# A change to a kernel

A Trainium2 kernel in Tile. Each change is traced through the code before it is run; then its result is given, and at the end why.

## The inputs

From the reference program:

~~~python
kernel_name = 'mk_perceiver_d2_seqx_r4_81c5ff'
~~~

The reference program's inputs, by name, type and shape:

~~~text
x: float32 [16, 64, 256]
ctx_1024: float32 [16, 1601, 256]
mask_BxS2_if0: int32 [16, 1601]
L0_xattn_Wk: float32 [256, 256]
L0_xattn_bk: float32 [256]
L0_xattn_Wv: float32 [256, 256]
L0_xattn_bv: float32 [256]
L0_xattn_Wq: float32 [256, 256]
L0_xattn_bq: float32 [256]
L0_xattn_Woff: float32 [80, 256]
L0_xattn_boff: float32 [80]
L0_xattn_Wo: float32 [256, 256]
L0_xattn_bo: float32 [256]
L0_attn_Wq: float32 [256, 256]
L0_attn_bq: float32 [256]
L0_attn_Wk: float32 [256, 256]
L0_attn_bk: float32 [256]
L0_attn_Wv: float32 [256, 256]
L0_attn_bv: float32 [256]
L0_attn_Wo: float32 [256, 256]
L0_attn_bo: float32 [256]
L0_attn_layerscale: float32 [256]
L0_ffn_router_scale: float32 [256]
L0_ffn_router_w: float32 [256, 8]
L0_ffn_gating_w: float32 [8, 2, 512, 256]
L0_ffn_linear_w: float32 [8, 512, 256]
L0_ffn_per_expert_scale: float32 [8]
L1_xattn_Wq: float32 [256, 1024]
L1_xattn_Wk: float32 [256, 1024]
L1_xattn_Wv: float32 [256, 1024]
L1_xattn_Wk_ip: float32 [256, 1024]
L1_xattn_Wv_ip: float32 [256, 1024]
L1_xattn_Wo: float32 [1024, 256]
L1_xattn_bo: float32 [256]
L1_attn_in_proj_w: float32 [512, 256]
L1_attn_conv_w: float32 [256, 4]
L1_attn_conv_b: float32 [256]
L1_attn_x_proj_w: float32 [33, 256]
L1_attn_A_log: float32 [256, 16]
L1_attn_D_param: float32 [256]
L1_attn_out_proj_w: float32 [256, 256]
L1_ffn_router_w: float32 [32, 256]
L1_ffn_router_bias: float32 [32]
L1_ffn_gate_w: float32 [32, 128, 256]
L1_ffn_up_w: float32 [32, 128, 256]
L1_ffn_down_w: float32 [32, 256, 128]
L1_ffn_sgate_w: float32 [512, 256]
L1_ffn_sup_w: float32 [512, 256]
L1_ffn_sdown_w: float32 [256, 512]
~~~

## The kernel

This version passes the check below. Parts that the changes do not touch are left out, as marked.

~~~python
import math
from contextlib import ExitStack
import concourse.bass as bass
import concourse.tile as tile
from concourse import mybir
from concourse._compat import with_exitstack
from concourse.masks import make_identity
F32 = mybir.dt.float32
I32 = mybir.dt.int32
AF = mybir.ActivationFunctionType
ALU = mybir.AluOpType
AX = mybir.AxisListType
PSUM = bass.MemoryType.PSUM
DRAM = bass.MemoryType.DRAM
P = 128
B, S, D = 16, 64, 256
M = 1601
KC = D // P
H0, NK, HD0 = 16, 5, 16
NS = H0 * NK
LEFT = -NK // 2
HU = 4
RP = 2
E0, HID0, TOP0 = 8, 512, 2
H1, HD1, INNER, TEXT = 16, 64, 1024, 77
IMG = M - TEXT
NHP = H1 // 2
CM = IMG // P
CR = IMG - CM * P
NCH = CM + 1
NB = NCH // 4
NST, NCONV = 16, 4
E1, HID1, TOP1, HS1 = 32, 128, 4, 512
NPAIR = B * S // P
NG = 4
TG = NPAIR // NG
TOK = TG * P
LN_EPS = 1e-5
BIAS_A = [("bkv", 512), ("bq", 256), ("boff", NS), ("bo", 256), ("abqkv", 768), ("abo", 256),
          ("als", 256), ("pes", E0), ("xbo", 256)]
@with_exitstack
def perceiver_kernel(ctx: ExitStack, tc: tile.TileContext, a: dict, out: bass.AP):
    nc = tc.nc
    def mk(pool, shape, tag, dtype=F32, bufs=None):
        return pool.tile(list(shape), dtype, tag=tag, name=tag, bufs=bufs)
    const = ctx.enter_context(tc.tile_pool(name="const", bufs=1))
    small = ctx.enter_context(tc.tile_pool(name="small", bufs=3))
    dram = ctx.enter_context(tc.tile_pool(name="dram", bufs=1, space=DRAM))
    ident = mk(const, [P, P], "ident")
    make_identity(nc, ident)
    x4 = mk(const, [P, NPAIR, D], "x4")
    def copy(i, o, x):
        if i % 2:
            nc.scalar.copy(o, x)
        else:
            nc.vector.tensor_copy(o, x)
    def mm(o, pairs):
        for i, (l, r) in enumerate(pairs):
            nc.tensor.matmul(o, lhsT=l, rhs=r, start=i == 0, stop=i == len(pairs) - 1)
    def layer_norm(pairs, tag):
        n = len(pairs)
        mv = mk(small, [P, n, 2], f"mv{n}")
        for i, (x, _) in enumerate(pairs):
            st = mk(small, [P, 6], "bst", bufs=4)
            nc.vector.bn_stats(st, x)
# ... lines 66 to 70 left out
        nc.vector.reciprocal(rs, sd)
        for i, (x, o) in enumerate(pairs):
            nc.vector.tensor_scalar(o, x, mv[:, i, 0:1], rs[:, i : i + 1], ALU.subtract, ALU.mult)
    def ranks(pool, l, n, tri, k, tag):
# ... lines 75 to 86 left out
    def softmax_rows(l, n, tag):
        mx = mk(small, [P, 1], f"smx{tag}")
        nc.vector.tensor_reduce(mx, l, AX.X, ALU.max, negate=True)
        p = mk(small, [P, n], f"smp{tag}")
        sm = mk(small, [P, 1], f"sms{tag}")
        nc.scalar.activation(p, l, AF.Exp, bias=mx, accum_out=sm)
        nc.vector.reciprocal(sm, sm)
        nc.vector.tensor_scalar(p, p, sm, None, ALU.mult)
        return p
    def lower(pool, n, tag):
        t = mk(pool, [P, n, n], tag)
        nc.gpsimd.memset(t, 1.0)
        nc.gpsimd.affine_select(out=t, in_=t, pattern=[[1, n], [-1, n]], compare_op=ALU.is_gt,
                                fill=0.0, base=0, channel_multiplier=0)
        return t
    kp = "(k p) n -> p k n"
    psc = ctx.enter_context(tc.tile_pool(name="psc", bufs=4, space=PSUM))
    pmm = ctx.enter_context(tc.tile_pool(name="pmm", bufs=4, space=PSUM))
    def bank():
        return mk(pmm, [P, 512], "mm")
    def big():
        return mk(psc, [P, 512], "st")
    def transposes(blocks, ncol=P):
        rows = blocks[0].shape[0]
        t = bank().rearrange("p (i n) -> p i n", n=P)
        for i, b in enumerate(blocks):
            nc.tensor.transpose(t[:ncol, i, :rows], b, ident[:rows, :rows])
        return t
    def load(pool, tag, src, shape, bufs=None):
        t = mk(pool, shape, tag, bufs=bufs)
        nc.sync.dma_start(out=t, in_=src)
        return t
    def normed(tiles, tag, pool):
        xn = mk(pool, [P, len(tiles), D], tag + "n", bufs=1)
        layer_norm([(x4[:, j, :], xn[:, i, :]) for i, j in enumerate(tiles)], tag)
        return xn
    def turned(xn, n, tag, pool):
        xt = mk(pool, [P, KC, n * P], tag + "t", bufs=1)
        for i in range(0, n, 2):
            m = min(2, n - i)
            tp = transposes([xn[:, i + t, k * P : (k + 1) * P] for k in range(KC) for t in range(m)])
            nc.scalar.copy(
                xt[:, :, i * P : (i + m) * P].rearrange("p k (t n) -> p k t n", n=P),
                tp[:, : KC * m, :].rearrange("p (k t) n -> p k t n", t=m),
            )
        return xt
    def biases(pool, tag, names, src):
        at, i0, o = 0, None, {}
        for name, n in BIAS_A:
            if name in names:
                i0 = at if i0 is None else i0
                o[name] = (at - i0, n)
                i1 = at + n
            at += n
        t = mk(pool, [P, i1 - i0], tag, bufs=1)
        nc.sync.dma_start(out=t, in_=src[i0:i1].unsqueeze(0).to_broadcast([P, i1 - i0]))
        return {k: t[:, a0 : a0 + n] for k, (a0, n) in o.items()}
    def run(z, n=1):
        for _ in range(n):
            next(z, None)
    def drain(z):
        for _ in z:
            pass
    def chain(gens):
        for z in gens:
            yield from z() if callable(z) else z
    att = []
    for t in range(TG):
        z = mk(const, [P, P], f"att{t}")
        nc.gpsimd.memset(z, 0.0)
        att.append(z)
    qbds = [mk(const, [P, NHP, 2, 2, S], f"qbd{i}") for i in range(2)]
    pts = [mk(const, [P, NCH, P], f"pt{i}") for i in range(2)]
    tri0 = lower(const, E0, "tri0")
    rws = mk(const, [P, KC, E0], "rws")
    rsc = mk(const, [P, KC], "rsc")
    sx = ctx.enter_context(ExitStack())
    xw = sx.enter_context(tc.tile_pool(name="xw", bufs=1))
    tables = [mk(dram, [H0 * M, 4 * HD0], f"tab{j}") for j in range(NPAIR)]
    ktd = mk(dram, [B, P, NHP, TEXT], "ktd")
    vtd = mk(dram, [B * TEXT, INNER], "vtd")
    cvs = {}
    sgp = ExitStack()
    tc.swap_default_side()
    gp = sgp.enter_context(tc.tile_pool(name="gp", bufs=2))
    tc.swap_default_side()
    skv = ExitStack()
    kvp = skv.enter_context(tc.tile_pool(name="kvp", bufs=2))
    wkv = load(kvp, "wkv", a["wkvT"].rearrange(kp, p=P), [P, KC, 512], 1)
    nc.scalar.dma_start(out=x4, in_=a["x"].rearrange("(t p) d -> p t d", p=P))
    mi = mk(gp, [B, M], "g", I32, bufs=4)
    nc.scalar.dma_start(out=mi, in_=a["mask"])
    bias = biases(gp, "brow", ("bkv", "bq", "boff"), a["bias_a"])
    wq = load(kvp, "wq", a["wqT"].rearrange(kp, p=P), [P, KC, D], 1)
    woff = load(kvp, "woff", a["woffT"].rearrange(kp, p=P), [P, KC, NS], 1)
    bqc = load(kvp, "bqc", a["bq"].rearrange("(k p) -> p k", p=P), [P, KC], 1)
    qp = mk(gp, [P, NPAIR, D], "qp", bufs=1)
    wt = mk(gp, [P, NPAIR, NS, 2], "wt", bufs=1)
    ix = mk(gp, [P, NPAIR, NS], "ix", I32, bufs=1)
    qb = mk(gp, [P, NPAIR, H0], "qb", bufs=1)
    mk1 = lambda n, tag, dt=F32: mk(kvp, [P, n], tag, dt, bufs=1)
    ones = mk(kvp, [B, S], "ones", bufs=1)
    nc.gpsimd.memset(ones, 1.0)
    qi, hi = mk1(NS, "qi", I32), mk1(NS, "hi", I32)
    for j in range(2):
        r = slice(j * S, (j + 1) * S)
        nc.gpsimd.iota(qi[r].rearrange("p (h k) -> p h k", h=H0), [[0, H0], [1, NK]], base=LEFT, channel_multiplier=1)
        nc.gpsimd.iota(hi[r].rearrange("p (h k) -> p h k", h=H0), [[M, H0], [0, NK]], base=j * M * H0, channel_multiplier=0)
    lt, sgn, la, nla, il, zl = (mk1(NPAIR, n) for n in ("lt", "sgn", "la", "nla", "il", "zl"))
    qref, hbase = mk1(NS, "qref"), mk1(NS, "hbase")
    def lengths():
        mf = mk(gp, [B, M], "g", bufs=4)
        nc.vector.tensor_copy(mf, mi)
        ln = mk(kvp, [B, 1], "ln", bufs=1)
        nc.vector.tensor_reduce(ln, mf, AX.X, ALU.add)
        nc.vector.tensor_scalar(ln, ln, -1.0, float(M - 1), ALU.mult, ALU.add)
        dg = mk(kvp, [B, B], "dg", bufs=1)
        nc.vector.tensor_scalar(dg, ident[:B, :B], ln, None, ALU.mult)
        nc.vector.tensor_copy(qref, qi)
        nc.vector.tensor_copy(hbase, hi)
        yield
        pl = bank()
        dge = dg.rearrange("p (j two) -> p two j", two=2)
        for j in range(2):
            nc.tensor.matmul(pl[j * S : (j + 1) * S, :NPAIR], lhsT=ones, rhs=dge[:, j, :], start=True, stop=True)
        nc.vector.tensor_copy(lt, pl[:, :NPAIR])
        nc.vector.tensor_scalar(sgn, lt, 0.0, -2.0, ALU.is_lt, ALU.mult)
        nc.vector.tensor_scalar(sgn, sgn, 1.0, None, ALU.add)
        nc.vector.tensor_tensor(la, lt, sgn, ALU.mult)
        nc.vector.tensor_scalar(nla, la, -1.0, None, ALU.mult)
        nc.vector.reciprocal(il, la)
        nc.vector.tensor_scalar(zl, il, 0.0, None, ALU.mult)
        yield
    def samples(g):
        t0 = g * TG
        xn = normed(range(t0, t0 + TG), "s", kvp)
        yield
        xt = turned(xn, TG, "s", kvp)
        yield
        for t in range(TG):
            pq = bank()
            mm(pq[:, :D], [(xt[:, k, t * P : (t + 1) * P], wq[:, k, :]) for k in range(KC)])
            nc.vector.tensor_tensor(qp[:, t0 + t, :], pq[:, :D], bias["bq"], ALU.add)
        qt = mk(kvp, [P, KC, TOK], "qt", bufs=1)
        for e in range(KC):
            pq = bank()
            mm(pq[:, :TOK], [(wq[:, k, e * P : (e + 1) * P], xt[:, k, :]) for k in range(KC)])
            nc.vector.tensor_scalar(qt[:, e, :], pq[:, :TOK], bqc[:, e : e + 1], None, ALU.add)
        yield
        x_ = mk(kvp, [P, TG, NS], "x_", bufs=1)
        u = mk(kvp, [P, TG, NS], "u_", bufs=1)
        ui = mk(kvp, [P, TG, NS], "ui", I32, bufs=1)
        for t in range(TG):
            j = t0 + t
            c = slice(j, j + 1)
            po = bank()
            mm(po[:, :NS], [(qt[:, e, t * P : (t + 1) * P], woff[:, e, :]) for e in range(KC)])
            xs, us = x_[:, t, :], u[:, t, :]
            nc.vector.tensor_tensor(xs, po[:, :NS], bias["boff"], ALU.add)
            nc.vector.tensor_tensor(xs, xs, qref, ALU.add)
            nc.vector.tensor_scalar(xs, xs, sgn[:, c], None, ALU.mult)
            nc.vector.tensor_scalar(ui[:, t, :], xs, il[:, c], None, ALU.mult)
            nc.vector.tensor_copy(us, ui[:, t, :])
            nc.vector.scalar_tensor_tensor(xs, us, nla[:, c], xs, ALU.mult, ALU.add)
            nc.vector.tensor_scalar(us, xs, 0.0, la[:, c], ALU.is_lt, ALU.mult)
            nc.vector.tensor_tensor(xs, xs, us, ALU.add)
            nc.vector.tensor_scalar(xs, xs, sgn[:, c], 1.0 / (M - 1), ALU.mult, ALU.mult)
        nc.vector.tensor_scalar(x_, x_, 2.0, -1.0, ALU.mult, ALU.add)
        nc.vector.tensor_scalar(x_, x_, 1.0, float(M), ALU.add, ALU.mult)
        nc.vector.tensor_scalar(x_, x_, -1.0, 0.5, ALU.add, ALU.mult)
        f0 = mk(kvp, [P, TG, NS], "f0", bufs=1)
        nc.vector.tensor_copy(ui, x_)
        nc.vector.tensor_copy(f0, ui)
        nc.vector.tensor_tensor(u, f0, x_, ALU.is_gt)
        nc.vector.tensor_tensor(f0, f0, u, ALU.subtract)
        nc.vector.tensor_scalar(f0, f0, 0.0, float(M - 2), ALU.max, ALU.min)
        nc.vector.tensor_tensor(x_, x_, f0, ALU.subtract)
        wg_ = wt[:, t0 : t0 + TG]
        for c in range(2):
            if c:
                nc.vector.tensor_scalar(x_, x_, -1.0, None, ALU.add)
            nc.vector.tensor_scalar(u, x_, -1.0, 1.0, ALU.mult, ALU.add)
            nc.vector.scalar_tensor_tensor(u, x_, 1.0, u, ALU.add, ALU.min)
            nc.vector.tensor_scalar(wg_[:, :, :, c], u, 0.0, None, ALU.max)
        for t in range(TG):
            j = t0 + t
            nc.vector.tensor_scalar(wt[:, j], wt[:, j], zl[:, j : j + 1], None, ALU.add)
            nc.vector.tensor_tensor(f0[:, t, :], f0[:, t, :], hbase, ALU.add)
        nc.vector.tensor_scalar(ix[:, t0 : t0 + TG, :], f0, float(2 * HD0), None, ALU.mult)
        for t in range(TG):
            y = mk(gp, [P, D], "pr", bufs=1)
            nc.vector.tensor_tensor(
                y.rearrange("p (h d) -> p h d", d=HD0), qp[:, t0 + t, :].rearrange("p (h d) -> p h d", d=HD0),
                bias["bkv"].rearrange("p (h e) -> p h e", h=H0)[:, :, :HD0], ALU.mult,
            )
            nc.vector.tensor_reduce(qb[:, t0 + t, :], y.rearrange("p (h d) -> p h d", d=HD0), AX.X, ALU.add)
        yield
    def keys_values():
        held = None
        def project(b, m0, w, r, cxt):
            tab = tables[b // 2].rearrange("n e -> (n e)").rearrange("(b h m e) -> b h m e", b=2, h=H0, e=2 * HD0)
            kv = mk(kvp, [P, H0, RP, 2 * HD0], "kv", bufs=2)
            for i in range(r):
                pk = big()
                mm(pk[:w], [(cxt[:, k * r + i, :w], wkv[:, k, :]) for k in range(KC)])
                nc.scalar.copy(kv[:w, :, i, :], pk[:w].rearrange("p (h e) -> p h e", h=H0))
            nc.scalar.dma_start(
                out=tab[b % 2, :, m0 : m0 + w * r, :].rearrange("h (p r) e -> p h (r e)", r=r),
                in_=kv[:w, :, :r, :].rearrange("p h r e -> p h (r e)"),
            )
        for b in range(B):
            for m0 in range(0, M, RP * P):
                w = min(P, M - m0)
                r = RP if w == P else 1
                cx = mk(kvp, [P, RP, D], "cx", bufs=3)
                nc.sync.dma_start(
                    out=cx[:w, :r, :], in_=a["ctx"][b, m0 : m0 + w * r, :].rearrange("(p r) d -> p r d", r=r)
                )
                tp = transposes([cx[:w, i, k * P : (k + 1) * P] for k in range(KC) for i in range(r)])
                cxt = mk(kvp, [P, KC * RP, P], "cxt")
                nc.scalar.copy(cxt[:, : KC * r, :w], tp[:, : KC * r, :w])
                if held:
                    project(*held)
                held = (b, m0, w, r, cxt)
                yield
        project(*held)
        yield
    units = [(j, h0) for j in range(NPAIR) for h0 in range(0, H0, HU)]
    gts = {}
    def gather(i):
        j, h0 = units[i]
        gt = gts[i] = mk(gp, [P, HU, NK * 2, 2 * HD0], "g", bufs=4)
        gf = gt.rearrange("p h j e -> p (h j e)")
        for s in range(HU * NK):
            nc.gpsimd.indirect_dma_start(
                out=gf[:, s * 4 * HD0 : (s + 1) * 4 * HD0],
                out_offset=None,
                in_=tables[j],
                in_offset=bass.IndirectOffsetOnAxis(ap=ix[:, j, h0 * NK + s : h0 * NK + s + 1], axis=1),
            )
    def attend(i):
        j, h0 = units[i]
        if j not in cvs:
            cvs[j] = mk(const, [P, D], "cv", bufs=4)
        cv = cvs[j]
        n = HU * NK
        hs = slice(h0, h0 + HU)
        gt = gts.pop(i)
        w = wt[:, j, h0 * NK : h0 * NK + n, :].rearrange("p (h k) c -> p h (k c)", k=NK)
        q = qp[:, j, h0 * HD0 : (h0 + HU) * HD0].rearrange("p (h d) -> p h d", d=HD0)
        sh = [P, HU, 2 * NK, HD0]
        pr = mk(gp, sh, "pr", bufs=1)
        nc.vector.tensor_tensor(pr, gt[:, :, :, :HD0], q.unsqueeze(2).to_broadcast(sh), ALU.mult)
        s2 = mk(gp, [P, HU, 2 * NK], "s2")
        nc.vector.tensor_reduce(s2, pr, AX.X, ALU.add)
# ... lines 342 to 347 left out
        nc.vector.tensor_tensor(sc, sc, mx.unsqueeze(2).to_broadcast([P, HU, NK]), ALU.subtract)
        nc.scalar.activation(sc, sc, AF.Exp, scale=0.5 / math.sqrt(HD0))
        yield
        nc.vector.tensor_reduce(mx, sc, AX.X, ALU.add)
# ... lines 352 to 355 left out
            s2.rearrange("p h (k c) -> p h k c", c=2),
            w.rearrange("p h (k c) -> p h k c", c=2),
            sc.unsqueeze(3).to_broadcast([P, HU, NK, 2]),
            ALU.mult,
        )
        nc.vector.tensor_tensor(pr, gt[:, :, :, HD0:], s2.unsqueeze(3).to_broadcast(sh), ALU.mult)
        c4 = cv[:, h0 * HD0 : (h0 + HU) * HD0].rearrange("p (h d) -> p h d", d=HD0)
        nc.vector.tensor_reduce(c4, pr.rearrange("p h j d -> p h d j"), AX.X, ALU.add)
        nc.vector.tensor_reduce(mx, s2, AX.X, ALU.add)
        vb = mk(gp, [P, HU, HD0], "vb")
        nc.vector.tensor_tensor(
            vb, bias["bkv"].rearrange("p (h e) -> p h e", h=H0)[:, h0 : h0 + HU, HD0:],
            mx.unsqueeze(2).to_broadcast([P, HU, HD0]), ALU.mult,
        )
        nc.vector.tensor_tensor(c4, c4, vb, ALU.add)
        if i + 4 < len(units):
            gather(i + 4)
        yield
    def texts(tp_):
        rows = B * TEXT
        nt = (rows + P - 1) // P
        tx = mk(tp_, [P, nt, D], "tx")
        for b in range(B):
            r = b * TEXT
            while r < (b + 1) * TEXT:
                e = min((b + 1) * TEXT, (r // P + 1) * P)
                nc.gpsimd.dma_start(
                    out=tx[r % P : r % P + e - r, r // P, :], in_=a["ctx"][b, r - b * TEXT : e - b * TEXT, :]
                )
                r = e
        wvt = load(tp_, "wvt", a["xwv"].rearrange(kp, p=P), [P, KC, INNER])
        wks = [load(tp_, "kts", a["xwkT"][h * 512 : (h + 1) * 512, :].rearrange("(c p) d -> p c d", p=P), [P, 4, D], 2)
               for h in range(2)]
        wkt = mk(tp_, [P, KC, INNER], "wkt")
        tt = mk(tp_, [P, KC, rows], "tt")
        yield
        for h in range(2):
            for k in range(KC):
                tp = transposes([wks[h][:, c, k * P : (k + 1) * P] for c in range(4)])
                nc.scalar.copy(wkt[:, k, h * 512 : (h + 1) * 512], tp.rearrange("p i n -> p (i n)"))
            yield
        for c in range(nt):
            w = min(P, rows - c * P)
            tp = transposes([tx[:w, c, k * P : (k + 1) * P] for k in range(KC)])
            nc.scalar.copy(tt[:, :, c * P : c * P + w], tp[:, :KC, :w])
            if c % 2:
                yield
        n4 = 4 * TEXT
        for q in range(B // 4):
            for hp in range(NHP):
                if hp % 4 == 0:
                    kt = mk(tp_, [P, 4, n4], "kts", bufs=2)
                pk = bank()
                mm(pk[:, :n4], [(wkt[:, k, hp * P : (hp + 1) * P], tt[:, k, q * n4 : (q + 1) * n4]) for k in range(KC)])
                nc.scalar.copy(kt[:, hp % 4, :], pk[:, :n4])
                if hp % 4 == 3:
                    for i in range(4):
                        nc.sync.dma_start(out=ktd[q * 4 + i, :, hp - 3 : hp + 1, :], in_=kt[:, :, i * TEXT : (i + 1) * TEXT])
                if hp % 2:
                    yield
        for c in range(nt):
            w = min(P, rows - c * P)
            v = mk(tp_, [P, INNER], "vtw", bufs=2)
            for h in range(2):
                pv = bank()
                mm(pv[:w], [(tt[:, k, c * P : c * P + w], wvt[:, k, h * 512 : (h + 1) * 512]) for k in range(KC)])
                nc.scalar.copy(v[:w, h * 512 : (h + 1) * 512], pv[:w])
            nc.sync.dma_start(out=vtd[c * P : c * P + w, :], in_=v[:w])
            yield
    def middle(g, lp):
        tiles = range(g * TG, (g + 1) * TG)
        xg = x4[:, g * TG : (g + 1) * TG, :]
        def wload(src, shape):
            return load(lp, "w", src, shape, 4)
        bs = biases(lp, "lbias", ("bo", "abqkv", "abo", "als", "pes"), a["bias_a"])
        wo = wload(a["woT"].rearrange(kp, p=P), [P, KC, D])
        aw2 = [wload(a["awqkvT"].rearrange(kp, p=P)[:, :, c0 : c0 + n], [P, KC, n]) for c0, n in ((0, 2 * D), (2 * D, D))]
        awo = wload(a["awoT"].rearrange(kp, p=P), [P, KC, D])
        cts = []
        for t in range(TG):
            cv = cvs.pop(g * TG + t)
            tp = transposes([cv[:, k * P : (k + 1) * P] for k in range(KC)])
            ct = mk(lp, [P, KC, P], "ct")
            nc.scalar.copy(ct, tp[:, :KC, :])
            cts.append(ct)
        yield
        for t in range(TG):
            po = bank()
            mm(po[:, :D], [(cts[t][:, k, :], wo[:, k, :]) for k in range(KC)])
            xs = xg[:, t, :]
            nc.vector.tensor_tensor(xs, xs, bs["bo"], ALU.add)
            nc.vector.tensor_tensor(xs, po[:, :D], xs, ALU.add)
        xn = normed(tiles, "x", lp)
        yield
        xt = turned(xn, TG, "x", lp)
        yield
        qkv = mk(lp, [P, TG, 3 * D], "qkv", bufs=1)
        for t in range(TG):
            cols = slice(t * P, (t + 1) * P)
            for i, (c0, n) in enumerate(((0, 2 * D), (2 * D, D))):
                pq = bank()
                mm(pq[:, :n], [(xt[:, k, cols], aw2[i][:, k, :]) for k in range(KC)])
                nc.vector.tensor_tensor(qkv[:, t, c0 : c0 + n], pq[:, :n], bs["abqkv"][:, c0 : c0 + n], ALU.add)
            yield
# ... lines 460 to 463 left out
        for t in range(TG):
            tp = transposes([qk[2 * t + i][:, k * P : (k + 1) * P] for i in range(2) for k in range(KC)])
            qkt = mk(lp, [P, 4, P], "qkt")
            nc.scalar.copy(qkt, tp)
            qkts.append(qkt)
        yield
        for t in range(TG):
            ps = bank()
            mm(ps[:, :P], [(qkts[t][:, 2 + k, :], qkts[t][:, k, :]) for k in range(KC)])
            for j in range(2):
                r = slice(j * S, (j + 1) * S)
# ... lines 475 to 479 left out
        for t in range(TG):
# ... lines 481 to 487 left out
            ot = mk(lp, [P, KC, P], "ct")
            nc.scalar.copy(ot.rearrange("p k n -> p (k n)"), pv[:, : KC * P])
            ots.append(ot)
        yield
        for t in range(TG):
            pp = bank()
            mm(pp[:, :D], [(ots[t][:, e, :], awo[:, e, :]) for e in range(KC)])
            y = mk(lp, [P, D], "y")
            nc.vector.tensor_tensor(y, pp[:, :D], bs["abo"], ALU.add)
            nc.vector.tensor_tensor(y, y, bs["als"], ALU.mult)
            nc.vector.tensor_tensor(xg[:, t, :], xg[:, t, :], y, ALU.add)
        xn = normed(tiles, "x", lp)
        yield
        xt = turned(xn, TG, "x", lp)
        ss = mk(lp, [P, TG], "ss")
        for t in range(TG):
            y = mk(lp, [P, D], "y")
            nc.scalar.activation(y, xn[:, t, :], AF.Square, accum_out=ss[:, t : t + 1])
        nc.vector.tensor_scalar(ss, ss, 1.0 / D, 1e-6, ALU.mult, ALU.add)
        nc.scalar.activation(ss, ss, AF.Sqrt)
# ... lines 508 to 510 left out
        for t in range(TG):
            pr = bank()
            mm(pr[:, :E0], [(xt[:, k, t * P : (t + 1) * P], rws[:, k, :]) for k in range(KC)])
            l = mk(lp, [P, E0], "lg")
            nc.vector.tensor_scalar(l, pr[:, :E0], ss[:, t : t + 1], 1.0 / math.sqrt(D), ALU.mult, ALU.mult)
# ... lines 516 to 527 left out
        nh = HID0 // 2
        held = None
        def second(e, act, lin):
            po = bank().rearrange("p (t d) -> p t d", t=TG)
            for t in range(TG):
                mm(po[:, t, :], [(act[:, c, t * P : (t + 1) * P], lin[:, c, :]) for c in range(HID0 // P)])
                nc.vector.scalar_tensor_tensor(
                    xg[:, t, :], po[:, t, :], cw[:, t, e : e + 1], xg[:, t, :], ALU.mult, ALU.add
                )
# ... lines 537 to 558 left out
    class Cross:
        def __init__(self, xc):
            self.xc = xc
            self.n = 0
            self.cn, self.ctx, self.kt, self.vt, self.ptt = {}, {}, {}, {}, {}
            self.qf, self.yt, self.w, self.ot, self.os = {}, {}, {}, {}, {}
            self.xn, self.pe = {}, {}
        def loads(self, b):
            if b >= B:
                return
            cn = self.cn[b] = mk(self.xc, [P, NCH, D + 1], "cn", bufs=2)
            nc.gpsimd.memset(cn[:, :, D:], 1.0)
            nc.sync.dma_start(
                out=cn[:, :CM, :D], in_=a["ctx"][b, TEXT : TEXT + CM * P, :].rearrange("(p c) d -> p c d", c=CM)
            )
            nc.sync.dma_start(out=cn[:CR, CM, :D], in_=a["ctx"][b, TEXT + CM * P :, :])
        def text_loads(self, b):
            if b >= B:
                return
            self.kt[b] = load(self.xp, "kt", ktd[b], [P, NHP, TEXT], 1)
            vt = self.vt[b] = mk(self.xp, [P, INNER], "vt", bufs=2)
            nc.sync.dma_start(out=vt[:TEXT], in_=vtd[b * TEXT : (b + 1) * TEXT, :])
        def weights(self, b, h):
            if b < B:
                self.w[b, h] = load(xw, "wk", a["xwkiT"][h * 512 : (h + 1) * 512, :].rearrange("(c p) d -> p c d", p=P), [P, 4, D], 2)
        def turn(self, b):
# ... lines 585 to 589 left out
            for k in range(KC):
# ... lines 591 to 599 left out
                nc.scalar.copy(ct[:, k, IMG:], ct[:, k, : NCH * P - IMG])
        def queries(self, t, part):
            if t >= NPAIR:
                return
# ... lines 604 to 635 left out
        def text_turn(self, b, h):
            if b >= B:
                return
            if h == 0:
                self.ptt[b] = mk(self.xp, [P, NHP, P], "ptt", bufs=2)
            pe = self.pe.pop((b, h))
            tp = transposes([pe[:, i, :] for i in range(4)], TEXT)
            nc.scalar.copy(self.ptt[b][:TEXT, h * 4 : h * 4 + 4, :], tp[:TEXT])
        def fold(self, n):
            if n >= B * NHP:
                return
            b, hp = divmod(n, NHP)
            w = self.w[b, hp // 4]
            rhs = qbds[b // 2 % 2][:, hp, b % 2].rearrange("p h q -> p (h q)")
            pf = bank()
            for k in range(KC):
                nc.tensor.matmul(pf[:, k * P : (k + 1) * P], lhsT=w[:, hp % 4, k * P : (k + 1) * P], rhs=rhs,
                                 start=True, stop=True)
            qf = self.qf[n] = mk(self.xp, [P, KC, P], "qf", bufs=2)
            nc.scalar.copy(qf.rearrange("p c n -> p (c n)"), pf[:, : KC * P])
        def out(self, n):
# ... lines 657 to 669 left out
            nc.scalar.copy(self.yt[t][:, hp, bb, :], py[:, :S])
        def project(self, t):
            if t < 0:
                return
            yt = self.yt.pop(t)
            po = bank()
            for q4 in range(2):
                w = load(xw, "wq", a["xwo"][q4 * 512 : (q4 + 1) * 512, :].rearrange("(c p) d -> p c d", p=P), [P, 4, D], 2)
                for c in range(4):
                    nc.tensor.matmul(
                        po[:, :D], lhsT=yt[:, q4 * 4 + c].rearrange("p b q -> p (b q)"), rhs=w[:, c, :],
                        start=q4 + c == 0, stop=q4 * 4 + c == NHP - 1,
                    )
            xs = x4[:, t, :]
            nc.vector.tensor_tensor(xs, xs, xbo, ALU.add)
            nc.vector.tensor_tensor(xs, po[:, :D], xs, ALU.add)
        def product(self, n, part, po):
            b = n // NHP
            pt, cn = pts[n % 2], self.cn[b]
            for c in range(part * 4, part * 4 + 4):
                w = P if c < CM else CR
                nc.tensor.matmul(po, lhsT=pt[:w, c, :], rhs=cn[:w, c, :], start=c == 0, stop=c == NCH - 1)
        def turn_out(self, n):
            if n < 0:
                return
            os_ = self.os.pop(n)
            tp = transposes([os_[:, k * P : (k + 1) * P] for k in range(KC)])
            ot = self.ot[n] = mk(self.xp, [P, KC, P], "ot", bufs=2)
            nc.scalar.copy(ot, tp[:, :KC, :])
# ... lines 699 to 802 left out
    NR = 2 * NST + 1
    NS2 = TOK // S
    rows_d = [mk(dram, [NR, TOK], f"rows{g}") for g in range(NG)]
    class Ssm:
        def __init__(self, mp):
            self.mp = mp
            self.w_in = load(mp, "w_in", a["minT"].rearrange(kp, p=P), [P, KC, 2 * D])
            self.w_xp = load(mp, "w_xp", a["mxpT"].rearrange(kp, p=P), [P, KC, NR])
            self.w_out = load(mp, "w_out", a["moutT"].rearrange(kp, p=P), [P, KC, D])
            self.cw = load(mp, "cw", a["mconv"].rearrange(kp, p=P), [P, KC, NCONV])
            self.cb = load(mp, "cb", a["mconvb"].rearrange("(k p) -> p k", p=P), [P, KC])
            self.dp = load(mp, "dp", a["mD"].rearrange("(k p) -> p k", p=P), [P, KC])
            self.al = load(mp, "al", a["mA"].rearrange(kp, p=P), [P, KC, NST])
        def begin(self):
            nc.scalar.activation(self.al, self.al, AF.Exp)
            nc.vector.tensor_scalar(self.al, self.al, -1.0, None, ALU.mult)
            yield
        def group(self, g):
# ... lines 821 to 852 left out
            def spread(r0, n, tag, bufs):
                t = mk(mp, [P, n, TOK], tag, bufs=bufs)
                nc.sync.dma_start(out=t, in_=rows_d[g][r0 : r0 + n, :].unsqueeze(0).to_broadcast([P, n, TOK]))
                return t
# ... lines 857 to 872 left out
            nc.vector.scalar_tensor_tensor(q_, q_, 1.0, e_, ALU.add, ALU.mult)
            nc.vector.tensor_scalar(dt, dt, 0.0, None, ALU.max)
            nc.vector.scalar_tensor_tensor(dt, q_, 2.0, dt, ALU.mult, ALU.add)
            yield
            dx = mk(mp, sh, "dx")
            y = mk(mp, sh, "ys")
            nc.vector.tensor_tensor(dx, xc, dt.unsqueeze(1).to_broadcast(sh), ALU.mult)
            for c in range(KC):
                nc.vector.tensor_scalar(y[:, c, :], xc[:, c, :], dp[:, c : c + 1], None, ALU.mult)
            def decay(n):
                da = mk(mp, sh, "da", bufs=2)
                for c in range(KC):
                    nc.scalar.activation(da[:, c, :], dt, AF.Exp, scale=al[:, c, n : n + 1])
                nc.gpsimd.memset(da.rearrange("p c (b s) -> p (c b) s", s=S)[:, :, 0:1], 0.0)
                return da
            da = decay(0)
            yield
            for n in range(NST):
                i = n - n % 2
                pb, pc = bc[i]
                nxt = decay(n + 1) if n + 1 < NST else None
                db = mk(mp, sh, "db", bufs=2)
                nc.vector.tensor_tensor(db, dx, pb[:, n % 2, :].unsqueeze(1).to_broadcast(sh), ALU.mult)
# ... lines 896 to 902 left out
                nc.gpsimd.tensor_tensor(y, y, hc, ALU.add)
                if n % 2 and i + 4 < NST:
                    bc[i + 4] = (spread(i + 4, 2, "pb", 2), spread(NST + i + 4, 2, "pc", 2))
                da = nxt
# ... lines 907 to 909 left out
            for t in range(TG):
                po = bank()
                mm(po[:, :D], [(y[:, c, t * P : (t + 1) * P], w_out[:, c, :]) for c in range(KC)])
                nc.vector.tensor_tensor(x4[:, g * TG + t, :], po[:, :D], x4[:, g * TG + t, :], ALU.add)
            yield
    def mixture(tiles, ep, side):
        nt, t0 = len(tiles), tiles[0]
        nn = nt * P
        xn = normed(tiles, "f", ep)
        xt = turned(xn, nt, "f", ep)
        gw = mk(ep, [P, nt, E1], "gw", bufs=2)
        def router(t):
            pr = bank()
            mm(pr[:, :E1], [(xt[:, k, t * P : (t + 1) * P], rw[:, k, :]) for k in range(KC)])
            l = mk(ep, [P, E1], "lg1", bufs=2)
            nc.vector.tensor_tensor(l, pr[:, :E1], rb, ALU.add)
# ... lines 926 to 934 left out
        def second(e, act, wd):
            for i in range(0, nt, 2):
                po = bank().rearrange("p (t d) -> p t d", t=2)
                for t in range(2):
                    mm(po[:, t, :], [(act[:, (i + t) * P : (i + t + 1) * P], wd)])
                if e < 0:
                    xs = x4[:, t0 + i : t0 + i + 2, :]
                    nc.vector.tensor_tensor(xs, po, xs, ALU.add)
                else:
                    for t in range(2):
                        xs = x4[:, t0 + i + t, :]
                        nc.vector.scalar_tensor_tensor(xs, po[:, t, :], gw[:, i + t, e : e + 1], xs, ALU.mult, ALU.add)
        held = None
        for e in range(-(HS1 // P), E1):
            wg = mk(ep, [P, KC, 2, HID1], "wg", bufs=4)
            wd = mk(ep, [P, D], "wd", bufs=5)
            if e < 0:
                c = e + HS1 // P
                for k in range(KC):
                    nc.sync.dma_start(out=wg[:, k], in_=a["sguT"][k * P : (k + 1) * P, :, c * P : (c + 1) * P])
                nc.sync.dma_start(out=wd, in_=a["sdownT"][c * P : (c + 1) * P, :])
            else:
                nc.sync.dma_start(out=wg, in_=a["guT"][e].rearrange("(k p) i h -> p k i h", p=P))
                nc.sync.dma_start(out=wd, in_=a["down1T"][e])
            pg, pu = big()[:, :nn], big()[:, :nn]
            mm(pg, [(wg[:, k, 0, :], xt[:, k, :]) for k in range(KC)])
            mm(pu, [(wg[:, k, 1, :], xt[:, k, :]) for k in range(KC)])
            if held:
                second(*held)
            act = mk(ep, [P, nn], "act", bufs=3)
            sl = mk(ep, [P, nn], "sl", bufs=2)
            nc.scalar.activation(sl, pg, AF.Silu)
            nc.vector.tensor_tensor(act, sl, pu, ALU.mult)
            if e < 0:
                router(e + HS1 // P)
            held = (e, act, wd)
            if side is not None:
                next(side, None)
        second(*held)
        nc.sync.dma_start(
            out=out[t0 * P : (t0 + nt) * P, :].rearrange("(t p) d -> p t d", p=P), in_=x4[:, t0 : t0 + nt, :]
        )
    ET = mybir.EngineType
    with tc.manual_schedule(engines={ET.PE, ET.DVE, ET.Activation}):
        for z in qbds:
            nc.gpsimd.memset(z, 0.0)
        for z in pts:
            nc.gpsimd.memset(z[:, CM, :], 0.0)
        nc.sync.dma_start(out=rsc, in_=a["rscale"].rearrange("(k p) -> p k", p=P))
        nc.sync.dma_start(out=rws, in_=a["router0"].rearrange(kp, p=P))
        xbo = biases(const, "xbo", ("xbo",), a["bias_a"])["xbo"]
        kv = keys_values()
        stx = ExitStack()
        tpp = stx.enter_context(tc.tile_pool(name="tpp", bufs=1))
        early = chain([lengths()] + [samples(g) for g in range(NG)])
        text = texts(tpp)
        s = 0
        attends = chain([(lambda i=i: attend(i)) for i in range(len(units))])
        done = 0
        def attend_to(n):
            nonlocal done
            while done < 2 * n:
                next(attends, None)
                done += 1
        mids = None
        for s in range(B * 7 + 1):
            run(kv)
            if s >= 1:
                run(early)
            if s == 14:
                for i in range(4):
                    gather(i)
            if s >= 18:
                run(text)
            if s == 78:
                drain(text)
                stx.close()
                tc.swap_default_side()
                slp = ExitStack()
                lp = slp.enter_context(tc.tile_pool(name="lp", bufs=2))
                tc.swap_default_side()
                for k in range(KC):
                    nc.vector.tensor_scalar(rws[:, k, :], rws[:, k, :], rsc[:, k : k + 1], None, ALU.mult)
            if s >= 26:
                n2 = (s - 26) * 2 // 5
                while done < min(n2, 2 * 16):
                    next(attends, None)
                    done += 1
            if done >= 2 * 8 and s > 78:
                if mids is None:
                    mids = middle(0, lp)
                run(mids)
        drain(kv)
        skv.close()
        if mids is None:
            attend_to(8)
            mids = middle(0, lp)
        wvi = load(xw, "wvi", a["xwvi"].rearrange(kp, p=P), [P, KC, INNER])
        xc = sx.enter_context(tc.tile_pool(name="xc", bufs=1))
        cr = Cross(xc)
        cr.loads(0)
        k = 0
        for _ in mids:
            k += 1
            if k % 4 == 0 and done < 2 * 16:
                next(attends, None)
                done += 1
        attend_to(16)
        k = 0
        for _ in middle(1, lp):
            k += 1
            if k % 4 == 0 and done < 2 * 20:
                next(attends, None)
                done += 1
        slp.close()
        xp = sx.enter_context(tc.tile_pool(name="xp", bufs=1))
        drain(cr.begin(xp))
        while done < 2 * len(units):
            cr.step(attends)
            done += 1
        sgp.close()
        tc.swap_default_side()
        slp = ExitStack()
        lp = slp.enter_context(tc.tile_pool(name="lp2", bufs=2))
        tc.swap_default_side()
# ... lines 1060 to 1064 left out
        tc.swap_default_side()
        sm_ = ExitStack()
        mp = sm_.enter_context(tc.tile_pool(name="mp", bufs=1))
        tc.swap_default_side()
# ... lines 1069 to 1078 left out
        ep = ctx.enter_context(tc.tile_pool(name="ep", bufs=1))
        tri1 = lower(ep, E1, "tri1")
        rw = load(ep, "rw", a["router1T"].rearrange(kp, p=P), [P, KC, E1])
        rb = load(ep, "rb", a["router1b"].unsqueeze(0).to_broadcast([P, E1]), [P, E1])
        side = ssm.group(3)
        mixture(range(0, 4), ep, side)
# ... lines 1085 to 1087 left out
def _arrays(i):
    import numpy as np
    n = {k: np.asarray(v) for k, v in i.items()}
    c = np.ascontiguousarray
    x0, a0, f0, x1, m1, f1 = "L0_xattn_", "L0_attn_", "L0_ffn_", "L1_xattn_", "L1_attn_", "L1_ffn_"
    def heads(w):
        return w.reshape(H0, 1, HD0, -1)
    wkv = np.concatenate([heads(n[x0 + "Wk"]), heads(n[x0 + "Wv"])], 1).reshape(2 * D, D)
    bkv = np.concatenate([heads(n[x0 + "bk"]), heads(n[x0 + "bv"])], 1).reshape(2 * D)
    rows = {
        "bkv": bkv, "bq": n[x0 + "bq"], "boff": n[x0 + "boff"], "bo": n[x0 + "bo"],
        "abqkv": np.concatenate([n[a0 + "bq"], n[a0 + "bk"], n[a0 + "bv"]]), "abo": n[a0 + "bo"],
        "als": n[a0 + "layerscale"], "pes": n[f0 + "per_expert_scale"], "xbo": n[x1 + "bo"],
    }
    gate = n[f0 + "gating_w"].reshape(E0, 2, 2, HID0 // 2, D).transpose(0, 2, 4, 1, 3)
    gu = np.stack([n[f1 + "gate_w"], n[f1 + "up_w"]], 1).transpose(0, 3, 1, 2)
    sgu = np.stack([n[f1 + "sgate_w"], n[f1 + "sup_w"]], 0).transpose(2, 0, 1)
# ... lines 1105 to 1141 left out
def kernel(**inputs):
# ... lines 1143 to 1149 left out
    aps = {
        k: nc.dram_tensor(f"in_{k}", v.shape, _mybir.dt.from_np(v.dtype), kind="ExternalInput").ap()
        for k, v in arrays.items()
    }
    o = nc.dram_tensor("out_0", (B * S, D), F32, kind="ExternalOutput").ap()
# ... lines 1155 to 1159 left out
~~~

## The check

Each version is built for the chip and then run in the instruction-level simulator with its race detector on. The run must end, and the outputs must be finite and agree with the reference within bounds. A version can fail by a data race, a semaphore race, a deadlock, NaN or inf, wrong values, a read of memory that it has not written, or a refusal by the build. The simulator fills memory that was never written with NaN and refuses most reads of bytes that still belong to an earlier tile. Tile gives a tile its slot at its first write; tiles of one tag take their slots in the order in which the code first writes them, while other ready work may be reordered; a deadlock over slots is found when the kernel is built. The race detector takes semaphore waits and drains, with what follows from them, as order. Queue order serves between TensorE's matmuls and transposes, except in the row-tile case below; on another engine it does not order a compute instruction's write after an earlier compute instruction's read, whatever the distance. It also counts as data races, when nothing orders them, two engines on one PSUM bank and 32-partition quadrant, reads included; two matmuls from different row tiles of one tiling mode into one bank and quadrant; and two Pool instructions in which different Q7 cores both read or both write the same 16 partitions, the cores being counted from each operand's start partition. A wait on an engine's compute instruction covers its earlier compute instructions. Most reads of SBUF or PSUM bytes last written under another tensor's name are refused, padding included.

## Change 1, to the kernel above

~~~diff
--- before.py
+++ after.py
@@ -20,7 +20,7 @@
 NS = H0 * NK
 LEFT = -NK // 2
 HU = 4
-RP = 2
+RP = 4
 E0, HID0, TOP0 = 8, 512, 2
 H1, HD1, INNER, TEXT = 16, 64, 1024, 77
 IMG = M - TEXT
@@ -172,20 +172,34 @@
     tc.swap_default_side()
     skv = ExitStack()
     kvp = skv.enter_context(tc.tile_pool(name="kvp", bufs=2))
+    stx = ExitStack()
+    tpp = stx.enter_context(tc.tile_pool(name="tpp", bufs=1))
+    spans = [(b, m0, RP if M - m0 >= RP * P else 1) for b in range(B) for m0 in range(0, M, RP * P)]
+    cxs = {}
+    def cx_load(i):
+        if i < len(spans):
+            b, m0, r = spans[i]
+            w = min(P, M - m0)
+            cx = cxs[i] = mk(kvp, [P, RP, D], "cx", bufs=2)
+            nc.sync.dma_start(
+                out=cx[:w, :r, :], in_=a["ctx"][b, m0 : m0 + w * r, :].rearrange("(p r) d -> p r d", r=r)
+            )
+    cx_load(0)
     wkv = load(kvp, "wkv", a["wkvT"].rearrange(kp, p=P), [P, KC, 512], 1)
+    cx_load(1)
     nc.scalar.dma_start(out=x4, in_=a["x"].rearrange("(t p) d -> p t d", p=P))
     mi = mk(gp, [B, M], "g", I32, bufs=4)
     nc.scalar.dma_start(out=mi, in_=a["mask"])
     bias = biases(gp, "brow", ("bkv", "bq", "boff"), a["bias_a"])
-    wq = load(kvp, "wq", a["wqT"].rearrange(kp, p=P), [P, KC, D], 1)
-    woff = load(kvp, "woff", a["woffT"].rearrange(kp, p=P), [P, KC, NS], 1)
-    bqc = load(kvp, "bqc", a["bq"].rearrange("(k p) -> p k", p=P), [P, KC], 1)
+    wq = load(tpp, "wq", a["wqT"].rearrange(kp, p=P), [P, KC, D], 1)
+    woff = load(tpp, "woff", a["woffT"].rearrange(kp, p=P), [P, KC, NS], 1)
+    bqc = load(tpp, "bqc", a["bq"].rearrange("(k p) -> p k", p=P), [P, KC], 1)
     qp = mk(gp, [P, NPAIR, D], "qp", bufs=1)
     wt = mk(gp, [P, NPAIR, NS, 2], "wt", bufs=1)
     ix = mk(gp, [P, NPAIR, NS], "ix", I32, bufs=1)
     qb = mk(gp, [P, NPAIR, H0], "qb", bufs=1)
-    mk1 = lambda n, tag, dt=F32: mk(kvp, [P, n], tag, dt, bufs=1)
-    ones = mk(kvp, [B, S], "ones", bufs=1)
+    mk1 = lambda n, tag, dt=F32: mk(tpp, [P, n], tag, dt, bufs=1)
+    ones = mk(tpp, [B, S], "ones", bufs=1)
     nc.gpsimd.memset(ones, 1.0)
     qi, hi = mk1(NS, "qi", I32), mk1(NS, "hi", I32)
     for j in range(2):
@@ -197,10 +211,10 @@
     def lengths():
         mf = mk(gp, [B, M], "g", bufs=4)
         nc.vector.tensor_copy(mf, mi)
-        ln = mk(kvp, [B, 1], "ln", bufs=1)
+        ln = mk(tpp, [B, 1], "ln", bufs=1)
         nc.vector.tensor_reduce(ln, mf, AX.X, ALU.add)
         nc.vector.tensor_scalar(ln, ln, -1.0, float(M - 1), ALU.mult, ALU.add)
-        dg = mk(kvp, [B, B], "dg", bufs=1)
+        dg = mk(tpp, [B, B], "dg", bufs=1)
         nc.vector.tensor_scalar(dg, ident[:B, :B], ln, None, ALU.mult)
         nc.vector.tensor_copy(qref, qi)
         nc.vector.tensor_copy(hbase, hi)
@@ -219,23 +233,23 @@
         yield
     def samples(g):
         t0 = g * TG
-        xn = normed(range(t0, t0 + TG), "s", kvp)
-        yield
-        xt = turned(xn, TG, "s", kvp)
+        xn = normed(range(t0, t0 + TG), "s", tpp)
+        yield
+        xt = turned(xn, TG, "s", tpp)
         yield
         for t in range(TG):
             pq = bank()
             mm(pq[:, :D], [(xt[:, k, t * P : (t + 1) * P], wq[:, k, :]) for k in range(KC)])
             nc.vector.tensor_tensor(qp[:, t0 + t, :], pq[:, :D], bias["bq"], ALU.add)
-        qt = mk(kvp, [P, KC, TOK], "qt", bufs=1)
+        qt = mk(tpp, [P, KC, TOK], "qt", bufs=1)
         for e in range(KC):
             pq = bank()
             mm(pq[:, :TOK], [(wq[:, k, e * P : (e + 1) * P], xt[:, k, :]) for k in range(KC)])
             nc.vector.tensor_scalar(qt[:, e, :], pq[:, :TOK], bqc[:, e : e + 1], None, ALU.add)
         yield
-        x_ = mk(kvp, [P, TG, NS], "x_", bufs=1)
-        u = mk(kvp, [P, TG, NS], "u_", bufs=1)
-        ui = mk(kvp, [P, TG, NS], "ui", I32, bufs=1)
+        x_ = mk(tpp, [P, TG, NS], "x_", bufs=1)
+        u = mk(tpp, [P, TG, NS], "u_", bufs=1)
+        ui = mk(tpp, [P, TG, NS], "ui", I32, bufs=1)
         for t in range(TG):
             j = t0 + t
             c = slice(j, j + 1)
@@ -254,7 +268,7 @@
         nc.vector.tensor_scalar(x_, x_, 2.0, -1.0, ALU.mult, ALU.add)
         nc.vector.tensor_scalar(x_, x_, 1.0, float(M), ALU.add, ALU.mult)
         nc.vector.tensor_scalar(x_, x_, -1.0, 0.5, ALU.add, ALU.mult)
-        f0 = mk(kvp, [P, TG, NS], "f0", bufs=1)
+        f0 = mk(tpp, [P, TG, NS], "f0", bufs=1)
         nc.vector.tensor_copy(ui, x_)
         nc.vector.tensor_copy(f0, ui)
         nc.vector.tensor_tensor(u, f0, x_, ALU.is_gt)
@@ -282,34 +296,44 @@
             nc.vector.tensor_reduce(qb[:, t0 + t, :], y.rearrange("p (h d) -> p h d", d=HD0), AX.X, ALU.add)
         yield
     def keys_values():
-        held = None
-        def project(b, m0, w, r, cxt):
-            tab = tables[b // 2].rearrange("n e -> (n e)").rearrange("(b h m e) -> b h m e", b=2, h=H0, e=2 * HD0)
-            kv = mk(kvp, [P, H0, RP, 2 * HD0], "kv", bufs=2)
-            for i in range(r):
+        held = kv = None
+        def project(i, cxt, q):
+            nonlocal kv
+            b, m0, r = spans[i]
+            w = min(P, M - m0)
+            if q == 0:
+                kv = mk(kvp, [P, H0, RP, 2 * HD0], "kv", bufs=2)
+            for c in range(2 * q, min(2 * q + 2, r)):
                 pk = big()
-                mm(pk[:w], [(cxt[:, k * r + i, :w], wkv[:, k, :]) for k in range(KC)])
-                nc.scalar.copy(kv[:w, :, i, :], pk[:w].rearrange("p (h e) -> p h e", h=H0))
-            nc.scalar.dma_start(
-                out=tab[b % 2, :, m0 : m0 + w * r, :].rearrange("h (p r) e -> p h (r e)", r=r),
-                in_=kv[:w, :, :r, :].rearrange("p h r e -> p h (r e)"),
-            )
-        for b in range(B):
-            for m0 in range(0, M, RP * P):
-                w = min(P, M - m0)
-                r = RP if w == P else 1
-                cx = mk(kvp, [P, RP, D], "cx", bufs=3)
-                nc.sync.dma_start(
-                    out=cx[:w, :r, :], in_=a["ctx"][b, m0 : m0 + w * r, :].rearrange("(p r) d -> p r d", r=r)
+                mm(pk[:w], [(cxt[:, c, k, :w], wkv[:, k, :]) for k in range(KC)])
+                nc.scalar.copy(kv[:w, :, c, :], pk[:w].rearrange("p (h e) -> p h e", h=H0))
+            if 2 * q + 2 >= r:
+                tab = tables[b // 2].rearrange("n e -> (n e)").rearrange("(b h m e) -> b h m e", b=2, h=H0, e=2 * HD0)
+                nc.scalar.dma_start(
+                    out=tab[b % 2, :, m0 : m0 + w * r, :].rearrange("h (p r) e -> p h (r e)", r=r),
+                    in_=kv[:w, :, :r, :].rearrange("p h r e -> p h (r e)"),
                 )
-                tp = transposes([cx[:w, i, k * P : (k + 1) * P] for k in range(KC) for i in range(r)])
-                cxt = mk(kvp, [P, KC * RP, P], "cxt")
-                nc.scalar.copy(cxt[:, : KC * r, :w], tp[:, : KC * r, :w])
+        for i, (b, m0, r) in enumerate(spans):
+            w = min(P, M - m0)
+            cx = cxs.pop(i)
+            cxt = mk(kvp, [P, RP, KC, P], "cxt")
+            steps = (r + 1) // 2
+            for q in range(steps):
+                m = min(2, r - 2 * q)
+                tp = transposes([cx[:w, 2 * q + t, k * P : (k + 1) * P] for t in range(m) for k in range(KC)])
+                nc.scalar.copy(
+                    cxt[:, 2 * q : 2 * q + m, :, :w].rearrange("p r k n -> p (r k) n"), tp[:, : KC * m, :w]
+                )
+                if q + 1 == steps:
+                    cx_load(i + 2)
                 if held:
-                    project(*held)
-                held = (b, m0, w, r, cxt)
+                    for part in range((held[2] + 1) // 2):
+                        if min(part, steps - 1) == q:
+                            project(held[0], held[1], part)
                 yield
-        project(*held)
+            held = (i, cxt, r)
+        for q in range((held[2] + 1) // 2):
+            project(held[0], held[1], q)
         yield
     units = [(j, h0) for j in range(NPAIR) for h0 in range(0, H0, HU)]
     gts = {}
@@ -374,16 +398,16 @@
     def texts(tp_):
         rows = B * TEXT
         nt = (rows + P - 1) // P
-        tx = mk(tp_, [P, nt, D], "tx")
+        txs = [mk(tp_, [P, 4, D], "vtw", bufs=3) for _ in range(0, nt, 4)]
         for b in range(B):
             r = b * TEXT
             while r < (b + 1) * TEXT:
                 e = min((b + 1) * TEXT, (r // P + 1) * P)
                 nc.gpsimd.dma_start(
-                    out=tx[r % P : r % P + e - r, r // P, :], in_=a["ctx"][b, r - b * TEXT : e - b * TEXT, :]
+                    out=txs[r // P // 4][r % P : r % P + e - r, r // P % 4, :], in_=a["ctx"][b, r - b * TEXT : e - b * TEXT, :]
                 )
                 r = e
-        wvt = load(tp_, "wvt", a["xwv"].rearrange(kp, p=P), [P, KC, INNER])
+        wvt = load(xw, "wvi", a["xwv"].rearrange(kp, p=P), [P, KC, INNER])
         wks = [load(tp_, "kts", a["xwkT"][h * 512 : (h + 1) * 512, :].rearrange("(c p) d -> p c d", p=P), [P, 4, D], 2)
                for h in range(2)]
         wkt = mk(tp_, [P, KC, INNER], "wkt")
@@ -396,7 +420,7 @@
             yield
         for c in range(nt):
             w = min(P, rows - c * P)
-            tp = transposes([tx[:w, c, k * P : (k + 1) * P] for k in range(KC)])
+            tp = transposes([txs[c // 4][:w, c % 4, k * P : (k + 1) * P] for k in range(KC)])
             nc.scalar.copy(tt[:, :, c * P : c * P + w], tp[:, :KC, :w])
             if c % 2:
                 yield
@@ -415,7 +439,7 @@
                     yield
         for c in range(nt):
             w = min(P, rows - c * P)
-            v = mk(tp_, [P, INNER], "vtw", bufs=2)
+            v = mk(tp_, [P, INNER], "vtw", bufs=3)
             for h in range(2):
                 pv = bank()
                 mm(pv[:w], [(tt[:, k, c * P : c * P + w], wvt[:, k, h * 512 : (h + 1) * 512]) for k in range(KC)])
@@ -984,8 +1008,6 @@
         nc.sync.dma_start(out=rws, in_=a["router0"].rearrange(kp, p=P))
         xbo = biases(const, "xbo", ("xbo",), a["bias_a"])["xbo"]
         kv = keys_values()
-        stx = ExitStack()
-        tpp = stx.enter_context(tc.tile_pool(name="tpp", bufs=1))
         early = chain([lengths()] + [samples(g) for g in range(NG)])
         text = texts(tpp)
         s = 0
~~~

### Trace

1. The diff, in order.
 - `RP` goes from 2 to 4. This sizes `cx`, `cxt` and `kv`.
 - `stx`/`tpp` open right after `kvp`. New `spans`, `cxs` and `cx_load` appear, with `cx` at bufs 2 and two loads issued up front.
 - `wq`, `woff`, `bqc`, `ones`, the `mk1` tiles, `ln`, `dg` and the tiles of `samples` move from `kvp` to `tpp`.
 - `keys_values` is rewritten: up to two transpose groups per span, projection in parts, `cxt` as `[P, RP, KC, P]`.
 - `texts`: `tx` becomes three `vtw` tiles (bufs 3), `wvt` moves to `xw` tag `wvi`, and `v` has bufs 3.
 - The old opening of `tpp` is removed.

2. Spans by hand. `range(0, 1601, 512)` gives m0 = 0, 512, 1024, 1536. The remainders are 1601, 1089, 577 and 65, so r = 4, 4, 4, 1. The last has w = min(128, 65) = 65. Coverage is 3·512 + 65 = 1601 rows, each once. There are 64 spans. The yields per batch are 2+2+2+1 = 7, so 112 plus the final one is 113, which equals the `B * 7 + 1` loop. The pacing by `s` is kept.

3. Do the gathers still come after the table writes in program order? `gather(0..3)` is traced at s == 14, after 15 runs of `kv`. Run 15 is span 8 (b=2, m0=0), q=0. There `held` is span 7 (b=1, r=1), with one part: `min(0, 1) == 0`, so it is projected at q=0. Since `2*q+2 >= r` is 2 >= 1, its DMA is emitted in that run. Table 0 is complete before the gathers are traced. For j=1 the first gather comes at the end of attend 0, where `done` reaches 2, so s >= 31. Table 1 completes at s = 28. Later ones need s around 20j+11 against 14(j+1), and the margin widens. The order is kept.

4. Parts of `project`. For r=4, q=0 handles c = 0, 1 and q=1 handles c = 2, 3; the DMA is at q=1 (4 >= 4). For a one-step current span (r=1) and a held r=4 span, `min(part, 0) == 0` holds for parts 0 and 1, so both are emitted. For two steps and a held r=1 span, part 0 falls on q=0. The tail projects span 63, one part. `kv` is allocated only at q=0 and shared through `nonlocal kv`, so both parts fill one tile. The DMA reads `kv[:w, :, :r, :]`, all of it written by then: c = 0..3, or c = 0 with 65 rows.

5. Indices of the transposes. Blocks run `for t ... for k`, so bank index is t·KC + k, at most 4, which fits the [P, 4, 128] bank. The destination `cxt[:, 2q:2q+m, :, :w]` flattened `(r k)` has r stride 256 and k stride 128, so it merges also at w = 65. The matmul reads `cxt[:, c, k, :w]`, which is row m0 + p·r + c, half k. Both the load and the table store use `(p r)`, so rows agree. No column beyond w is read. Output `pk[:w]` is 512 fp32, one bank, as the Trainium skill's PSUM page allows.

6. Slots of `cx`, bufs 2. Spans 0 and 1 are loaded before the loop. `cx_load(i + 2)` is called at `q + 1 == steps`, after the last transposes of `cx` i, whose slot it takes. So the wait is on instructions already traced, and the guard `i < len(spans)` stops at 64. For the middle span 30, load 32 follows the last transposes of 30. Every `cxs.pop(i)` finds its entry. No cycle is seen.

7. Slots of `cxt`, bufs 2. Tile i+1 takes the slot of i-1. All parts of i-1 are projected during span i, at the latest in its last step, so its last matmul precedes the first copy into i+1 on the manually ordered engines. `kv`, bufs 2: tile n+2 waits only for the store of n, emitted at n's last part. The four `st` banks are each copied out immediately after their matmuls. With two parts in one step, four banks are used in turn. This closes.

8. Can `tpp` close too early for the moved tiles? `lengths` yields twice and each `samples` four times, 18 in all, starting at s=1, so they end near s=18. `stx.close()` is at s == 78. What follows, `attend` and `middle`, also runs after `skv.close()` in the passing code (`attend_to(16)`), when the former `kvp` homes of these tiles were gone, and the printed parts read `qp`, `wt`, `ix`, `bias` and the gathered tiles from `gp`, and none of the moved tiles. Nothing later needs them. `tpp` sits above `kvp` on the same side and closes first, so the stack order holds. Tags do not collide: `sn`, `st`, `qt`, `x_` and the rest differ from `kts`, `wkt`, `tt`, `vtw`.

9. `vtw`. rows = 1232, nt = 10, so `range(0, 10, 4)` gives three tiles with bufs 3. First writes are in order 0, 1, 2 as r grows. Chunk 9 is index 1 of tile 2, with 80 rows written and `:w` = 80 read. `[P, 4, D]` and `[P, INNER]` are both 4096 bytes. The first `v` takes tile 0's slot, whose last transpose was traced in the earlier c loop; `v[:w]` is written in full before its store. Clean.

10. `wvi` in `xw`, bufs 1. The first tile holds `a["xwv"]` and is last read in the text value loop. `text` has 1+2+5+16+10 = 34 yields from s=18 and is drained by s=78. The second `load(xw, "wvi", ...)` comes after `drain(kv)`, so it waits on finished readers and cannot block them.

11. Space, per partition. `kvp` growth: `cx` 8192-6144 = 2048, `cxt` 8192-4096 = 4096, `kv` 32768/2 - 8192 = 8192; sum 14336. `tpp`: `tx` -10240, `wvt` -8192, `vtw` +4096; sum -14336. The moved tiles only change pool while both are open. `xw` already carried an 8192-byte `wvi` tag and lies below `kvp` for its whole life. So the peak with `kvp` and `tpp` is unchanged. From s=78, `kvp` with `lp` is smaller: the moved tiles, over 20 KiB, outweigh the 14 KiB growth.

12. Engine rules. The new accesses are PE transposes and matmuls to PSUM, ScalarE copies from PSUM in fp32, and plain DMAs from the SP, Activation and GpSimd queues. The Trainium skill's DMA page requires a wait on completion between dependent DMAs; Tile gives that for tracked tiles, the DRAM tables included. Partition steps stay in dim 0 on the SBUF side. Descriptor counts are small: `kv` store 128·16 runs over 16 engines.

13. Weighing. The riskiest new access is the gather of table 0 at s == 14 under the split projection; `if min(part, steps - 1) == q` emits the last one-row span in that very run. The two-slot `cx` prefetch is next, closed by its place after the transposes. No fault was followed to a failure, so a pass is the forecast.

Verdict before the run: it passes the check (chance of passing: 88 in 100).

### Result

The version passed the check. It also gave the right result on a Trainium2 chip.

## Why change 1 passed

A near version produced NaN or inf:

~~~text
NonfiniteError: tab0_91 has 384 nan elements, 4.6875% of the runs that the gather moves
~~~

From that version to this one:

~~~diff
--- before.py
+++ after.py
@@ -318,15 +318,17 @@
             cx = cxs.pop(i)
             cxt = mk(kvp, [P, RP, KC, P], "cxt")
-            for q in range(RP // 2):
-                if 2 * q < r:
-                    m = min(2, r - 2 * q)
-                    tp = transposes([cx[:w, 2 * q + t, k * P : (k + 1) * P] for t in range(m) for k in range(KC)])
-                    nc.scalar.copy(
-                        cxt[:, 2 * q : 2 * q + m, :, :w].rearrange("p r k n -> p (r k) n"), tp[:, : KC * m, :w]
-                    )
-                if q + 1 == RP // 2:
+            steps = (r + 1) // 2
+            for q in range(steps):
+                m = min(2, r - 2 * q)
+                tp = transposes([cx[:w, 2 * q + t, k * P : (k + 1) * P] for t in range(m) for k in range(KC)])
+                nc.scalar.copy(
+                    cxt[:, 2 * q : 2 * q + m, :, :w].rearrange("p r k n -> p (r k) n"), tp[:, : KC * m, :w]
+                )
+                if q + 1 == steps:
                     cx_load(i + 2)
-                if held and 2 * q < held[2]:
-                    project(held[0], held[1], q)
+                if held:
+                    for part in range((held[2] + 1) // 2):
+                        if min(part, steps - 1) == q:
+                            project(held[0], held[1], part)
                 yield
             held = (i, cxt, r)
~~~

The narrowest place is the trace order of table 0. `if s == 14:` issues `gather(0)` to `gather(3)` after 15 calls of `run(kv)`, and a gather depends only on stores traced before it. This version yields `steps = (r + 1) // 2` times per span: 2+2+2+1 = 7 per batch, so runs 1 to 14 cover batches 0 and 1. Run 15 is span 8, q=0, where `min(part, steps - 1) == q` projects span 7 and emits the last store of table 0. The gathers follow in the same pass, with no run to spare.

The near version looped `for q in range(RP // 2)` with a `yield` each time, 8 per batch, two even for a span with r = 1. Its run 15 is span 7, q=0, and projects only the first half of span 6. Span 6 would be stored in run 16 and span 7 in run 17, after the gathers were traced. Rows 1024 to 1600 of batch 1 were therefore unwritten.

The message fits: `tab0_91` is table 0, and 384 / 0.046875 = 8192 = 128 × 64, one indirect DMA's elements, with six 64-element runs' worth of NaN. Which indirect DMA it was is not printed, but only `gather(0)` to `gather(3)` read `tables[0]`, since `units` gives j = 0 to i = 0..3 alone. The deciding rule, that an earlier-traced read does not wait for a later-traced write, follows from Tile's recording dependences as instructions are traced, and fits the message; the simulator's NaN fill exposes it.

The trace in hindsight. The forecast was right. Step 3 decided it: it counted run 15 as span 8, q=0, and found span 7's store "emitted in that run"; step 13 named that same gather as the riskiest access. The recount agrees: 14 runs for two batches, and for table j completion at s = 14(j+1) against a first gather at s = 20j+11 for j from 1 to 4; the cap `min(n2, 2 * 16)` leaves the gathers of later tables until after `drain(kv)`. The sums of 14336 bytes, 113 runs, 18 and 34 yields also hold. Step 11 is false in its last sentence: the moved tiles come to 13196 bytes per partition before padding, not over 20 KiB, which is less than the 14336 bytes of growth, so from s=78 `kvp` beside `lp` is about 1.1 KB larger, not smaller; the pass shows that it fits. Step 5 has a slip: the index t·KC + k is at most 3, and 4 is the number of blocks. Step 8 rests partly on left-out lines of `attend` and `middle`, and steps 11 and 12 on how pools reserve space and how DRAM tables are tracked; the pass settles these doubts for this build.

To carry over. When a change alters how often a generator yields, recount which stores have been traced at each fixed-step consumer such as `if s == 14`, since a gather traced before its table's last store does not wait for it.
